# A change to a kernel

A Trainium2 kernel in raw Bass. Each change is traced through the code before it is run; then its result is given, and at the end why.

## The inputs

From the reference program:

~~~python
kernel_name = 'mk_decoder_preln_d1_seqx_r4_21a4c3'
~~~

The reference program's inputs, by name, type and shape:

~~~text
x: float32 [16, 256, 512]
ctx_2048: float32 [16, 256, 512]
L0_attn_Wqkv: float32 [1536, 512]
L0_attn_bqkv: float32 [1536]
L0_attn_Wo: float32 [512, 512]
L0_attn_bo: float32 [512]
L0_xattn_ssm_kernel: float32 [32, 512]
L0_xattn_D: float32 [32]
L0_ffn_gate_w: float32 [8, 512]
L0_ffn_w1: float32 [8, 512, 2048]
L0_ffn_b1: float32 [8, 2048]
L0_ffn_w2: float32 [8, 2048, 512]
L0_ffn_b2: float32 [8, 512]
~~~

## The kernel

This version passes the check below. Parts that the changes do not touch are left out, as marked.

~~~python
from contextlib import ExitStack
import concourse.bass as bass
from concourse import mybir
F32 = mybir.dt.float32
F32R = mybir.dt.float32r
BF16 = mybir.dt.bfloat16
I32 = mybir.dt.int32
U32 = mybir.dt.uint32
ALU = mybir.AluOpType
ACT = mybir.ActivationFunctionType
AX = mybir.AxisListType
P = 128
B, T, C = 16, 256, 512
KT = C // P
# ... lines 15 to 21 left out
def view(ap, offset, dims):
    return bass.AP(tensor=ap.tensor, offset=ap.offset + offset, ap=[list(ap.ap[0])] + [list(d) for d in dims])
def ge(eng, sem, count):
    if isinstance(count, int) and count <= 0:
        return
    eng.wait_ge(sem, count)
# ... lines 28 to 50 left out
TAPW = C + P
KX = CI * B + 64
PAIR = 576
HALVES = ((0, 320), (320, 576))
POOL_LOW = 2
# ... lines 56 to 59 left out
        self.k, self.parity = k, parity
# ... lines 61 to 71 left out
def attention(nc, x, Wqkv, bqkv, Wo, bo, cos_t, sin_t, ssm_kernel, ssm_D, x_mid, taps_d):
    with ExitStack() as ctx:
        def sb(name, shape, dt=F32):
            return ctx.enter_context(nc.sbuf_tensor(name, shape, dt))
        def sem(name):
            return ctx.enter_context(nc.semaphore(name))
        w_stage = sb("w_stage", [P, 4, C])
        y_rows, x_res = w_stage[:, 0:NT, :], w_stage[:, NT:2 * NT, :]
        wT_hi, wT_lo = sb("wT_hi", [P, KT, 3 * C], F32R), sb("wT_lo", [P, KT, 3 * C], F32R)
        woT_hi, woT_lo = sb("woT_hi", [P, KT, C], F32R), sb("woT_lo", [P, KT, C], F32R)
        bias_qk, bias_v, bo_rows = sb("bias_qk", [P, 8]), sb("bias_v", [P, KT]), sb("bo_rows", [P, C])
# ... lines 83 to 85 left out
        x_in = sb("x_in", [P, NT, C])
# ... lines 87 to 103 left out
        const_loaded, x_loaded, res_loaded = sem("const_loaded"), sem("x_loaded"), sem("res_loaded")
# ... lines 105 to 107 left out
        zeroed, const_built = sem("zeroed"), sem("const_built")
# ... lines 109 to 126 left out
        taps = q_rot[0:CH, :, :, :].rearrange("p a b c -> p (a b c)")[:, 0:C]
        taps_backwards = view(taps, C - 1, [[-1, C]])
# ... lines 129 to 137 left out
        def _(sp):
# ... lines 139 to 151 left out
            def body(b0, b1, b2, b3):
                if b3:
                    row3 = sp.snap(b3.n)
                    ge(sp, x_mid_stored, b3.n * 32)
                    sp.dma_start(x_res, x[row3].rearrange("(t p) c -> p t c", p=P)).then_inc(res_loaded, 16)
# ... lines 157 to 177 left out
        def _(pool):
            pool.memset(taps_hi[:, C:TAPW].bitcast(F32), 0.0).then_inc(taps_zeroed, 1)
            pool.memset(taps_lo[:, C:TAPW].bitcast(F32), 0.0).then_inc(taps_zeroed, 1)
            pool.memset(ident[:], 0.0).then_inc(zeroed, 1)
            pool.memset(mask_b[:], 0.0).then_inc(zeroed, 1)
            pool.wait_ge(zeroed, 2)
            pool.affine_select(out=ident[:], in_=ident[:], compare_op=ALU.not_equal, fill=1.0, base=0,
                               pattern=[[-1, P]], channel_multiplier=1).then_inc(zeroed, 1)
            pool.affine_select(out=mask_b[:], in_=mask_b[:], compare_op=ALU.is_ge, fill=MASKED, base=0,
                               pattern=[[-1, P]], channel_multiplier=1).then_inc(const_built, 1)
            pool.wait_ge(zeroed, 3)
            pool.tensor_copy(ident_b[:], ident[:]).then_inc(const_built, 1)
# ... lines 190 to 196 left out
            pool.tensor_copy(taps_hi[:, 0:C], taps_backwards).then_inc(taps_built, 1)
            pool.wait_ge(taps_built, 2)
            pool.tensor_tensor(taps_lo[:, 0:C], taps_backwards, taps_hi[:, 0:C].bitcast(F32), ALU.subtract).then_inc(taps_built, 1)
# ... lines 200 to 207 left out
            def body(b0, b1, b2, b3):
                for s in range(12):
                    if s == 3 and b3:
                        pool.wait_ge(res_loaded, b3.n * 16 + 16)
                        bo_both = view(bo_rows[:], 0, [[0, NT], [1, C]])
# ... lines 213 to 229 left out
        def _(act):
# ... lines 231 to 233 left out
            for k in range(KT):
                src = bqkv[2 * C + k * P:2 * C + (k + 1) * P].rearrange("(p o) -> p o", o=1)
# ... lines 236 to 319 left out
        def _(dve):
            def norm_stats(b):
                dve.wait_ge(x_loaded, b.n * 16 + 16)
                for t in range(NT):
                    dve.bn_stats(stats[:, t, :], x_in[:, t, :]).then_inc(stats_chain, 1)
                for t in range(NT):
                    wait_apart(dve, stats_chain, b.n * 6 + (t + 1), dve_passed)
                    dve.bn_aggr(mean_var[:, t, :], stats[:, t, :]).then_inc(stats_chain, 1)
                dve.wait_ge(stats_chain, b.n * 6 + 4)
                dve.tensor_scalar(var_eps[:], mean_var[:, :, 1], EPS, None, ALU.add).then_inc(stats_chain, 1)
                dve.wait_ge(stats_chain, b.n * 6 + 5)
                dve.tensor_scalar(newt[:].bitcast(I32), var_eps[:].bitcast(I32), 1, None,
                                  ALU.logical_shift_right).then_inc(stats_chain, 1)
                dve.wait_ge(stats_chain, b.n * 6 + 6)
                dve.tensor_scalar(rstd[:].bitcast(I32), newt[:].bitcast(I32), -1.0, MAGIC,
                                  ALU.mult, ALU.add).then_inc(guess_done, 1)
            def norm_apply(b):
                dve.wait_ge(newton_done, b.n * NEWTON + NEWTON)
                for t in range(NT):
                    dve.tensor_scalar(x_in[:, t, :], x_in[:, t, :], mean_var[:, t, 0:1], rstd[:, t:t + 1],
                                      ALU.subtract, ALU.mult).then_inc(xn_done, 1)
            norm_stats(Batch(0, 0))
            for w in range(16):
# ... lines 343 to 345 left out
                dve.tensor_tensor(lo, src, hi.bitcast(F32), ALU.subtract).then_inc(w_lo_done, 1)
                if w == 2:
                    norm_apply(Batch(0, 0))
# ... lines 349 to 358 left out
            def p_low(b, u):
                dve.wait_ge(p_hi_done, b.n * 12 + (u + 1))
                ge(dve, pv_done, b.n * 12 + (u - 1))
                dve.tensor_tensor(p_lo[:, u % 2, :], t_bank[u % 2][:], p_hi[:, u % 2, :].bitcast(F32),
                                  ALU.subtract).then_inc(p_lo_done, 1)
# ... lines 364 to 372 left out
            def body(b0, b1, b2, b3):
                for s in range(12):
# ... lines 375 to 385 left out
                    if s in ROTATED and b1:
                        i = ROTATED.index(s)
                        dve.wait_ge(r_hi_done, b1.n * 4 + (i + 1))
                        dve.tensor_tensor(r_lo[:, i % 2, :], q_rot[:, i % 2].rearrange("p m t -> p (m t)"),
                                          r_hi[:, i % 2, :].bitcast(F32), ALU.subtract).then_inc(r_lo_done, 1)
                    if s in (1, 2) and b1:
                        dve.wait_ge(xt_hi_done, b1.n * 2 + s)
                        cols = slice((s - 1) * P, s * P)
                        dve.tensor_tensor(xT_lo[:, :, cols], bank[:].rearrange("p (k t) -> p k t", k=KT),
                                          xT_hi[:, :, cols].bitcast(F32), ALU.subtract).then_inc(xt_lo_done, 1)
# ... lines 396 to 405 left out
                    if s in (5, 7) and b3:
                        t = (s - 5) // 2
                        dve.wait_ge(yt_hi_done, b3.n * 2 + (t + 1))
                        for k in range(KT):
                            cols = slice(t * P, (t + 1) * P)
                            ins = dve.scalar_tensor_tensor(out=yT_lo[:, k, cols], in0=bank[:, k * P:(k + 1) * P],
                                                           scalar=bias_v[:, k:k + 1], in1=yT_hi[:, k, cols].bitcast(F32),
                                                           op0=ALU.add, op1=ALU.subtract)
                        ins.then_inc(yt_lo_done, 1)
                    if s in (3, 10) and b1:
# ... lines 416 to 418 left out
                        dve.tensor_tensor(vs[:, t, :, 1, :], bank[:].rearrange("p (h d) -> p h d", d=HD),
                                          vs[:, t, :, 0, :].bitcast(F32), ALU.subtract).then_inc(v_lo_done, 1)
                    if s == 3 and b0:
                        norm_stats(b0)
                    if s == 7 and b0:
                        norm_apply(b0)
# ... lines 425 to 432 left out
        def _(pe):
# ... lines 434 to 437 left out
            pe.wait_ge(zeroed, 3)
# ... lines 439 to 446 left out
            pe.wait_ge(const_built, 2)
# ... lines 448 to 503 left out
            def general(s, b1, b3):
# ... lines 505 to 513 left out
                if s in (2, 9) and b1:
# ... lines 515 to 520 left out
                    project_rows((xT_hi, xT_lo), (wT_hi, wT_lo), slice(t * P, (t + 1) * P), slice(2 * C, 3 * C), bank, v_done)
# ... lines 522 to 536 left out
                        pe.wait_ge(qk_out, b1.n * 4 + 1)
                    if not b1:
                        pe.wait_ge(x_mid_done, b3.n * 2)
                        pe.wait_ge(v_lo_done, 2 * B)
                        pe.wait_ge(yt_lo_done, b3.n * 2)
                    pe.wait_ge(y_done, b3.n * 4 + 4)
                    for k in range(KT):
                        ins = pe.transpose(bank[:, k * P:(k + 1) * P], y_rows[:, t, k * P:(k + 1) * P], ident[:])
                    ins.then_inc(yt_done, 1)
                if s in (10, 11) and b3:
                    t = s - 10
                    pe.wait_ge(yt_lo_done, b3.n * 2 + (t + 1))
                    if b1:
                        pe.wait_ge(qk_out, b1.n * 4 + (t + 3))
                    else:
                        pe.wait_ge(x_mid_done, b3.n * 2)
                    project_rows((yT_hi, yT_lo), (woT_hi, woT_lo), slice(t * P, (t + 1) * P), slice(0, C), bank, wo_done)
            def body(b0, b1, b2, b3):
                for s in range(12):
                    if b2:
                        scores(b2, s)
                    if s == 0 and b3:
                        turn_probs(b3, 11)
                    if s >= 1 and b2:
                        turn_probs(b2, s - 1)
                    general(s, b1, b3)
                    if s <= 1 and b3:
                        values(b3, s + 10)
                    if s >= 2 and b2:
                        values(b2, s - 2)
            schedule(pe, body)
def weight_dst(w_qkv, w_o, psum, w):
    if w < 8:
        dst = w_qkv[:, :, w * P:(w + 1) * P].rearrange("p k (d r) -> p k r d", r=GH)
        return dst, psum[w % 8][:].rearrange("p (k r d) -> p k r d", k=KT, r=GH)
    dst = w_qkv[:, :, w * P:(w + 1) * P] if w < 12 else w_o[:, :, (w - 12) * P:(w - 11) * P]
    return dst, psum[w % 8][:].rearrange("p (k o) -> p k o", k=KT)
def rotary_tables():
    import numpy as np
    half = HD // 2
    p = np.arange(half, dtype=np.float32)
    theta = np.power(np.float32(10000.0), -np.power(np.float32(2.0), p) / np.float32(HD)).astype(np.float32)
    angle = np.arange(1, T + 1, dtype=np.float32)[:, None] * theta
    freq = (np.arange(P) // GH) % half
    sign = np.where(np.arange(P) < P // 2, 1.0, -1.0).astype(np.float32)[:, None]
    return np.cos(angle).T[freq].copy(), np.sin(angle).T[freq] * sign
def backwards(rows):
    return view(rows, P - 1, [[P, KT], [-1, P]])
class Head:
    def __init__(self, k, parity):
        self.k, self.parity = k, parity
        self.n = k * 2 + parity
class Step:
    def __init__(self, k, parity):
        self.k, self.parity = k, parity
        self.n = k * 2 + parity
    def head(self, d):
        if isinstance(self.n, int) and not 0 <= self.n + d < CH:
            return None
        return Head(self.k + (self.parity + d) // 2, (self.parity + d) % 2)
def conv_schedule(body):
    def run(eng):
        for n in range(-3, 4):
            body(Step(n // 2, n % 2))
        with eng.Fori(2, 14) as i:
            body(Step(i, 0))
            body(Step(i, 1))
        for n in range(28, 35):
            body(Step(n // 2, n % 2))
    return run
def split_product(pe, out, lhs, rhs, first, last):
    pe.matmul(out, lhs[0], rhs[0], start=first, stop=False)
    pe.matmul(out, lhs[0], rhs[1], start=False, stop=False)
    return pe.matmul(out, lhs[1], rhs[0], start=False, stop=last)
def convolution(nc, x_mid, ctx_in, taps_d, gate_w, logits, x_out, zT_d):
    with ExitStack() as ctx:
        def sb(name, shape, dt=F32):
            return ctx.enter_context(nc.sbuf_tensor(name, shape, dt))
        def sem(name):
            return ctx.enter_context(nc.semaphore(name))
# ... lines 617 to 623 stand in the diff
        kT = sb("kT", [P, KT, KX])
        qT = [sb(f"qT{i}", [P, KT, KX]) for i in range(2)]
        pairs = [sb(f"pairs{i}", [P, KT, PAIR]) for i in range(2)]
        kv_hi, kv_lo = ([sb(f"kv_{w}{i}", [P, KT, PAIR], F32R) for i in range(2)] for w in ("hi", "lo"))
        terms = [sb(f"terms{i}", [P, KT, TERM]) for i in range(2)]
        acc = sb("acc", [P, KT, P])
        zT_hi, zT_lo = sb("zT_hi", [P, KT, P], F32R), sb("zT_lo", [P, KT, P], F32R)
        stats, mean_var = sb("conv_stats", [P, 2, 6]), sb("conv_mean_var", [P, 2, 2])
        var_eps, rstd, newt = sb("conv_var_eps", [P, 2]), sb("conv_rstd", [P, 2]), sb("conv_newt", [P, 2])
        minus_mean, shift = sb("minus_mean", [P, 2]), sb("shift", [P, 2])
        half_var, three_halves = sb("half_var", [P, 2]), sb("three_halves", [P, 1])
        psum = [ctx.enter_context(nc.psum_tensor(f"conv_bank{i}", [P, 512], F32)) for i in range(8)]
# ... lines 636 to 642 stand in the diff
                 "norm_cleared", "stats0_chain", "stats1_chain", "guess_chain", "guess_done", "newton_done", "shift_done",
# ... lines 644 to 649 stand in the diff
        @block.sync
        def _(sp):
            sp.dma_start(gate_rows[:], gate_w).then_inc(S["gate_loaded"], 16)
            def body(step):
                early, front, split, tail, out = (step.head(d) for d in (3, 2, 1, -1, -2))
                if tail:
                    h = sp.snap(tail.n)
                    ge(sp, S["out_done"], tail.n)
                    sp.dma_start(res_rows[:], mid_v[bass.ds(h * P, P), :]).then_inc(S["res_loaded"], 16)
                if split:
                    h = sp.snap(split.n)
                    ge(sp, S["conv_done"], split.n * 4 - 4)
                    for w, dst in ((0, taps_hi), (1, taps_lo)):
                        band = taps_d[w, h, :]
                        band = bass.AP(tensor=band.tensor, offset=band.offset, ap=[[1, P], [1, C]])
                        sp.dma_start(dst[split.parity][:].bitcast(F32), band).then_inc(taps_loaded[split.parity], 16)
                if early:
                    h = sp.snap(early.n)
                    ge(sp, S["ctx_turned"], early.n)
                    src = ctx_in[:, bass.ds(h * CI, CI), :].rearrange("b i c -> i b c")
# ... lines 670 to 677 stand in the diff
                    sp.dma_start(x_out[h], out_rows[:]).then_inc(S["out_stored"], 16)
                if out:
                    h = sp.snap(out.n)
                    sp.wait_ge(S["z_lo_done"], out.n + 1)
                    sp.dma_start(zT_d[0, h], zT_hi[:].bitcast(F32)).then_inc(S["z_stored"], 16)
                    sp.dma_start(zT_d[1, h], zT_lo[:].bitcast(F32)).then_inc(S["z_stored"], 16)
            conv_schedule(body)(sp)
            sp.wait_ge(S["out_stored"], 16 * CH)
            sp.wait_ge(S["z_stored"], 32 * CH)
        @block.gpsimd
        def _(pool):
            pool.memset(ident[:], 0.0).then_inc(S["zeroed"], 1)
            pool.wait_ge(S["zeroed"], 1)
            pool.affine_select(out=ident[:], in_=ident[:], compare_op=ALU.not_equal, fill=1.0, base=0,
# ... lines 692 to 702 stand in the diff
                    for j, (a, b) in enumerate(((5, 4), (7, 6), (5, 8), (5, 7))):
                        if j >= 2:
# ... lines 705 to 710 stand in the diff
                    ge(pool, S["kv_lo_done"], front.n - 1)
                    k, p = kT[:], pairs[front.parity][:]
                    row = [KX, KT]
                    pool.tensor_tensor(view(p, 0, [[PAIR, KT], [P, 2], [1, P]]), view(k, 0, [row, [0, 2], [1, P]]),
                                       view(k, 0, [row, [B, 2], [1, P]]), ALU.mult).then_inc(S["pairs_done"], 1)
                    pool.tensor_tensor(view(p, 320, [[PAIR, KT], [P, 2], [1, P]]), view(k, 0, [row, [0, 2], [1, P]]),
                                       view(k, 2 * B, [row, [B, 2], [1, P]]), ALU.mult).then_inc(S["pairs_done"], 1)
                    pool.tensor_tensor(view(p, 256, [[PAIR, KT], [1, 64]]), view(k, 0, [row, [1, 64]]),
                                       view(k, 64, [row, [1, 64]]), ALU.mult).then_inc(S["pairs_done"], 1)
            conv_schedule(body)(pool)
        @block.scalar
        def _(act):
            def newton(step):
                done, base = S["newton_done"], (step.n + 1) * NEWTON15
                act.wait_ge(S["guess_done"], step.n + 2)
                act.activation(newt[:], rstd[:], ACT.Square).then_inc(done, 1)
                for i in range(3):
                    act.wait_ge(done, base + 5 * i + 1)
                    for w in range(2):
                        act.activation(newt[:, w:w + 1], newt[:, w:w + 1], ACT.Identity, bias=three_halves[:],
                                       scale=half_var[:, w:w + 1]).then_inc(done, 1)
                    act.wait_ge(done, base + 5 * i + 3)
                    for w in range(2):
                        act.activation(rstd[:, w:w + 1], rstd[:, w:w + 1], ACT.Identity, scale=newt[:, w:w + 1]).then_inc(done, 1)
                    act.wait_ge(done, base + 5 * i + 5)
                    if i < 2:
                        act.activation(newt[:], rstd[:], ACT.Square).then_inc(done, 1)
                for w in range(2):
                    ins = act.activation(shift[:, w:w + 1], minus_mean[:, w:w + 1], ACT.Identity, scale=rstd[:, w:w + 1])
                ins.then_inc(S["shift_done"], 1)
            def norm_apply(step, w, out, rows, done):
                act.wait_ge(S["shift_done"], step.n + 2)
                act.activation(out, rows, ACT.Identity, bias=shift[:, w:w + 1], scale=rstd[:, w:w + 1]).then_inc(done, 1)
            def body(step):
                front, split, out, last = (step.head(d) for d in (2, 1, -2, -3))
                if split:
                    act.wait_ge(S["pairs_done"], split.n * 3 + 3)
                    ge(act, S["conv_done"], split.n * 4 - 4)
                    act.activation(kv_hi[split.parity][:], pairs[split.parity][:], ACT.Copy).then_inc(S["kv_hi_done"], 1)
                if front:
                    act.wait_ge(S["ctx_turned"], front.n + 1)
                    ge(act, S["pairs_done"], front.n * 3)
                    src = kT_bank[:].rearrange("p (k t) -> p k t", k=KT)
                    act.activation(kT[:, :, 0:P], src, ACT.Copy).then_inc(S["kT_out"], 1)
                    act.activation(kT[:, :, P:KX], src[:, :, 0:64], ACT.Copy).then_inc(S["kT_out"], 1)
                if split or out:
                    newton(step)
                if last:
                    at = last.n if isinstance(last.n, int) else act.snap(last.n)
                    act.wait_ge(S["logits_done"], last.n + 1)
                    act.activation(logits[:, bass.ds(at * CI, CI)], logit_bank[:, 0:CI], ACT.Copy).then_inc(S["logits_out"], 1)
                if out:
                    ge(act, S["z_turned"], out.n)
# ... lines 764 to 770 stand in the diff
                    ge(act, S["logits_done"], out.n)
                    act.activation(zT_hi[:], z_bank[:].rearrange("p (k t) -> p k t", k=KT), ACT.Copy).then_inc(S["z_hi_done"], 1)
                if split:
                    act.wait_ge(S["mid_turned"], split.n + 1)
                    ge(act, S["terms_done"], split.n * 4 - 4)
                    src = qT_bank[:].rearrange("p (k t) -> p k t", k=KT)
                    q = qT[split.parity]
                    act.activation(q[:, :, 0:P], src, ACT.Copy).then_inc(S["qT_out"], 1)
                    act.activation(q[:, :, P:KX], src[:, :, 0:64], ACT.Copy).then_inc(S["qT_out"], 1)
            conv_schedule(body)(act)
        @block.vector
        def _(dve):
            for t in terms:
                dve.memset(view(t[:], P, [[TERM, KT], [P + B, 4], [1, B]]), 0.0).then_inc(S["terms_zeroed"], 1)
                dve.memset(view(t[:], 8 * P + 64, [[TERM, KT], [1, 64]]), 0.0).then_inc(S["terms_zeroed"], 1)
            dve.wait_ge(S["gate_turned"], 1)
            src = z_bank[:, 0:KT * CI].rearrange("p (k e) -> p k e", k=KT)
            dve.tensor_copy(gateT_hi[:], src).then_inc(S["gate_split"], 1)
            dve.wait_ge(S["gate_split"], 1)
            dve.tensor_tensor(gateT_lo[:], src, gateT_hi[:].bitcast(F32), ALU.subtract).then_inc(S["gate_split"], 1)
            dve.memset(mean_var[:], 0.0).then_inc(S["norm_cleared"], 1)
            dve.memset(three_halves[:], 1.5).then_inc(S["norm_cleared"], 1)
            dve.wait_ge(S["norm_cleared"], 2)
            dve.wait_ge(S["terms_zeroed"], 4)
            def norm_stats(h, w, rows):
                dve.bn_stats(stats[:, w, :], rows).then_inc(stats_chain[w], 1)
            def norm_mean_var(h, w):
                wait_apart(dve, stats_chain[w], h.n * 2 + 1, S["dve_passed"])
                dve.bn_aggr(mean_var[:, w, :], stats[:, w, :]).then_inc(stats_chain[w], 1)
            def guess(step, n):
                chain, base = S["guess_chain"], step.n * 4 + 8
                front, split, tail, out = (step.head(d) for d in (2, 1, -1, -2))
                if n == 0:
                    if split:
                        dve.wait_ge(S["mid_normed"], split.n + 1)
                    if out:
                        dve.wait_ge(S["out_normed"], out.n + 1)
                    if front:
                        dve.wait_ge(stats_chain[0], front.n * 2 + 2)
                    if tail:
                        dve.wait_ge(stats_chain[1], tail.n * 2 + 2)
                    dve.tensor_scalar(var_eps[:], mean_var[:, :, 1], EPS, None, ALU.add).then_inc(chain, 1)
                    dve.tensor_scalar(minus_mean[:], mean_var[:, :, 0], -1.0, None, ALU.mult).then_inc(chain, 1)
                    dve.tensor_scalar(half_var[:], mean_var[:, :, 1], EPS, -0.5, ALU.add, ALU.mult).then_inc(chain, 1)
                elif n == 1:
                    dve.wait_ge(chain, base + 3)
                    dve.tensor_scalar(newt[:].bitcast(I32), var_eps[:].bitcast(I32), 1, None,
                                      ALU.logical_shift_right).then_inc(chain, 1)
                else:
                    dve.wait_ge(chain, base + 4)
                    dve.tensor_scalar(rstd[:].bitcast(I32), newt[:].bitcast(I32), -1.0, MAGIC,
                                      ALU.mult, ALU.add).then_inc(S["guess_done"], 1)
            def products(h, lb):
                ya, yb = y_bank[lb % 2]
                q, t = qT[h.parity][:, lb, :], terms[h.parity][:, lb, :]
                a, b = ya[:], yb[:]
                if lb == 0:
                    dve.wait_ge(S["qT_out"], h.n * 2 + 2)
                    ge(dve, S["acc_turned"], h.n - 1)
                dve.wait_ge(S["conv_done"], h.n * 4 + (lb + 1))
                two = [[P, 2], [1, P]]
                for out, y, m in (
                    (view(t, 0, [[P + B, 2], [1, P]]), view(a, 0, two), view(q, 0, [[0, 2], [1, P]])),
                    (view(t, 2 * (P + B), [[P + B, 2], [1, P]]), view(b, 0, two), view(q, 0, [[0, 2], [1, P]])),
                    (view(t, 5 * P, [[1, P]]), view(a, P, [[1, P]]), view(q, B, [[1, P]])),
                    (view(t, 6 * P, two), view(b, 0, two), view(q, 2 * B, [[B, 2], [1, P]])),
                    (view(t, 4 * P + 64, [[4 * P - 64, 2], [1, 64]]), view(a, 2 * P, [[0, 2], [1, 64]]), view(q, 0, [[64, 2], [1, 64]])),
                ):
                    ins = dve.tensor_tensor(out, y, m, ALU.mult)
                ins.then_inc(S["terms_done"], 1)
            def body(step):
                front, split, conv, tail, out = (step.head(d) for d in (2, 1, 0, -1, -2))
                if conv:
                    products(conv, 1)
                if tail:
                    dve.wait_ge(S["terms_done"], tail.n * 4 + 4)
                    ge(dve, S["acc_turned"], tail.n)
                    rows = view(terms[tail.parity][:], 0, [[TERM, KT], [1, P], [P, 4]])
                    dve.tensor_reduce(acc[:], rows, AX.X, ALU.add).then_inc(S["acc_done"], 1)
                if conv:
                    products(conv, 2)
                if split:
                    dve.wait_ge(S["kv_hi_done"], split.n + 1)
                    dve.tensor_tensor(kv_lo[split.parity][:, POOL_LOW:KT], pairs[split.parity][:, POOL_LOW:KT],
                                      kv_hi[split.parity][:, POOL_LOW:KT].bitcast(F32),
                                      ALU.subtract).then_inc(S["kv_lo_done"], 1)
# ... lines 857 to 864 stand in the diff
                    ge(dve, S["out_stored"], tail.n * 16)
                    ge(dve, S["out_normed"], tail.n)
                    rows, res = (t[:].rearrange("p (k c) -> p k c", k=KT) for t in (out_rows, res_rows))
                    dve.tensor_tensor(rows, backwards(out_bank[:]), res, ALU.add).then_inc(S["out_done"], 1)
                if front:
                    norm_mean_var(front, 0)
                if tail:
                    dve.wait_ge(S["out_done"], tail.n + 1)
                    norm_stats(tail, 1, out_rows[:])
                if out:
                    dve.wait_ge(S["z_hi_done"], out.n + 1)
                    dve.tensor_tensor(zT_lo[:], z_bank[:].rearrange("p (k t) -> p k t", k=KT), zT_hi[:].bitcast(F32),
                                      ALU.subtract).then_inc(S["z_lo_done"], 1)
                if tail:
                    norm_mean_var(tail, 1)
                if split:
                    products(split, 0)
                if front or tail:
                    guess(step, 0)
                if front or tail:
                    guess(step, 1)
                    guess(step, 2)
            conv_schedule(body)(dve)
        @block.tensor
        def _(pe):
            pe.wait_ge(S["gate_loaded"], 16)
            pe.wait_ge(S["const_built"], 1)
            for k in range(KT):
                ins = pe.transpose(z_bank[:, k * CI:(k + 1) * CI], gate_rows[:, k * P:(k + 1) * P], ident[0:CI, 0:CI])
            ins.then_inc(S["gate_turned"], 1)
            def turn(bank, rows, done):
                for k in range(KT):
                    ins = pe.transpose(bank[:, k * P:(k + 1) * P], rows[:, k * P:(k + 1) * P], ident[:])
                ins.then_inc(done, 1)
            def convolve(h, lb):
                if lb == 0:
                    pe.wait_ge(S["kv_lo0_done"], h.n + 1)
                    pe.wait_ge(S["kv_lo_done"], h.n + 1)
                    pe.wait_ge(taps_loaded[h.parity], h.k * 32 + 32)
                ge(pe, S["terms_done"], h.n * 4 + (lb - 1))
                for mb in range(lb + 1):
                    r = slice(C - (lb - mb + 1) * P, C - (lb - mb) * P)
                    hi, lo = taps_hi[h.parity][:, r], taps_lo[h.parity][:, r]
                    for bank, (c0, c1) in zip(y_bank[lb % 2], HALVES):
                        ins = split_product(pe, bank[:, 0:c1 - c0], (hi, lo),
                                            (kv_hi[h.parity][:, mb, c0:c1], kv_lo[h.parity][:, mb, c0:c1]),
                                            mb == 0, mb == lb)
                ins.then_inc(S["conv_done"], 1)
            def body(step):
                front, split, conv, tail, out, last = (step.head(d) for d in (2, 1, 0, -1, -2, -3))
                if conv:
                    convolve(conv, 1)
                if front:
                    pe.wait_ge(S["ctx_loaded"], front.n * 16 + 16)
                    ge(pe, S["kT_out"], front.n * 2)
                    turn(kT_bank, ctx_rows, S["ctx_turned"])
                if last:
                    pe.wait_ge(S["z_lo_done"], last.n + 1)
                    for k in range(KT):
                        ins = split_product(pe, logit_bank[:, 0:CI], (zT_hi[:, k, :], zT_lo[:, k, :]),
                                            (gateT_hi[:, k, :], gateT_lo[:, k, :]), k == 0, k == KT - 1)
                    ins.then_inc(S["logits_done"], 1)
                if conv:
                    convolve(conv, 2)
                if conv:
                    convolve(conv, 3)
                if tail:
                    pe.wait_ge(S["half_summed"], tail.n * 4 + 4)
                    pe.wait_ge(S["acc_done"], tail.n + 1)
                    ge(pe, S["out_done"], tail.n)
                    for k in range(KT):
                        t = terms[tail.parity][:, k]
                        for n, rows in enumerate((t[:, 5 * P:6 * P], acc[:, k])):
                            ins = pe.matmul(out_bank[:, k * P:(k + 1) * P], rows, ident[:], start=(n == 0), stop=(n == 1))
                    ins.then_inc(S["acc_turned"], 1)
                if out:
                    if isinstance(out.n, int) and out.n == 0:
                        pe.wait_ge(S["gate_split"], 2)
                    pe.wait_ge(S["out_normed"], out.n + 1)
                    ge(pe, S["logits_out"], out.n)
                    turn(z_bank, z_rows, S["z_turned"])
                if split:
                    pe.wait_ge(S["mid_normed"], split.n + 1)
                    ge(pe, S["qT_out"], split.n * 2)
                    turn(qT_bank, q_rows, S["mid_turned"])
                if split:
                    convolve(split, 0)
# ... lines 952 to 957 left out
def experts(nc, logits, x_d, zT_d, w1, b1, w2, b2, out):
    with ExitStack() as ctx:
        def sb(name, shape, dt=F32):
            return ctx.enter_context(nc.sbuf_tensor(name, shape, dt))
        def sem(name):
            return ctx.enter_context(nc.semaphore("moe_" + name))
        w1_hi, w1_lo = sb("w1_hi", [P, FT, KT, P], F32R), sb("w1_lo", [P, FT, KT, P], F32R)
        w2_hi, w2_lo = sb("w2_hi", [P, FT, C], F32R), sb("w2_lo", [P, FT, C], F32R)
        w1_stage, w2_stage = sb("w1_stage", [P, 2, KT, P]), sb("w2_stage", [P, 2, C])
# ... lines 967 to 969 left out
        x_rows = [sb(f"x_rows{i}", [P, TB, C]) for i in range(2)]
        b1_rows, b1_cols, b2_rows = sb("b1_rows", [FT, 2, P]), sb("b1_cols", [P, 2, FT]), sb("b2_rows", [P, 2, C])
# ... lines 972 to 980 left out
        const_built, routed, total_done, exp_done = sem("const_built"), sem("routed"), sem("total_done"), sem("exp_done")
# ... lines 982 to 1001 left out
        def _(sp):
            def load(e, k, parity):
# ... lines 1004 to 1008 left out
                for w, dst in ((0, z_hi), (1, z_lo)):
                    src = zT_d[w, bass.ds(blk, TB)].rearrange("t p k c -> p t (k c)")
                    sp.dma_start(dst[parity][:].rearrange("p t k c -> p t (k c)").bitcast(F32), src).then_inc(z_loaded[parity], 16)
                ge(sp, x_stored[parity], k * 16 if e == 0 else k * 16 * TB + (64 - 4 * 16 * TB))
                sp.dma_start(x_rows[parity][:], x_d[bass.ds(blk, TB)].rearrange("t p c -> p t c")).then_inc(x_loaded[parity], 16)
            def store(e, it, parity):
                at = it if isinstance(it, int) else sp.snap(it)
                if e == 0:
# ... lines 1017 to 1019 left out
                    sp.dma_start(x_d[bass.ds(blk, TB)].rearrange("t p c -> p t c"), x_rows[parity][:]).then_inc(x_stored[parity], 16)
                    return
                for t in range(TB):
# ... lines 1023 to 1025 left out
                    dst = out[:, bass.ds(pos, CI), :].rearrange("b i c -> i b c")
# ... lines 1027 to 1061 left out
        def _(pool):
            pool.memset(ident[:], 0.0).then_inc(const_built, 1)
            pool.wait_ge(const_built, 1)
            pool.affine_select(out=ident[:], in_=ident[:], compare_op=ALU.not_equal, fill=1.0, base=0,
                               pattern=[[-1, FT]], channel_multiplier=1).then_inc(const_built, 1)
# ... lines 1067 to 1075 left out
            for j in range(FT):
# ... lines 1077 to 1081 left out
                pool.tensor_tensor(w1_lo[:, j], w1_stage[:, j % 2], w1_hi[:, j].bitcast(F32), ALU.subtract).then_inc(w_high1, 1)
                pool.wait_ge(w_high1, 3 * j + 3)
                pool.tensor_tensor(w2_lo[:, j], w2_stage[:, j % 2], w2_hi[:, j].bitcast(F32), ALU.subtract).then_inc(w_ready, 1)
# ... lines 1085 to 1112 left out
        def _(dve):
# ... lines 1114 to 1140 left out
            dve.tensor_tensor(own[:], own[:], view(inv[:], 0, [[0, 2], [1, CH]]), ALU.subtract).then_inc(routed, 1)
# ... lines 1142 to 1150 left out
            def low_weights(j):
                for n, (hi, lo, stage) in enumerate(((w1_hi, w1_lo, w1_stage), (w2_hi, w2_lo, w2_stage))):
                    dve.wait_ge(w_high0, 2 * j + n + 1)
                    ins = dve.tensor_tensor(lo[:, j], stage[:, j % 2], hi[:, j].bitcast(F32), ALU.subtract)
# ... lines 1155 to 1158 left out
            def body(e, k, parity):
                it = k * 2 + parity
                for j in range(FT):
# ... lines 1162 to 1165 left out
                    dve.tensor_tensor(h_lo[:, j % 2, :], hid[:, j % 2, :], h_hi[:, j % 2, :].bitcast(F32),
                                      ALU.subtract).then_inc(h_low, 1)
                    if j == 3:
                        at = dve.snap(it * TB)
                        dve.tensor_copy(share_now[:], share[:].rearrange("p n t -> p (n t)")[:, bass.ds(at, TB)]).then_inc(share_out, 1)
# ... lines 1171 to 1186 left out
        def _(pe):
            pe.sem_inc(y_part, 2)
            pe.wait_ge(const_built, 2)
# ... lines 1190 to 1230 left out
def decoder_layer(nc, a, out):
    x_mid = nc.dram_tensor("x_mid", (T, B, C), F32, kind="Internal").ap()
    taps_d = nc.dram_tensor("taps_d", (2, CH, TAPW), F32, kind="Internal").ap()
    x_d = nc.dram_tensor("x_d", (CH, P, C), F32, kind="Internal").ap()
# ... lines 1235 to 1239 left out
def kernel(**inputs):
# ... lines 1241 to 1246 left out
    given.update(cos=cos_t, sin=sin_t)
# ... lines 1248 to 1251 left out
    out = nc.dram_tensor("out_0", (B, T, C), F32, kind="ExternalOutput").ap()
    decoder_layer(nc, args, out)
    return run(nc, [arrays], core_ids=[0]).results[0]["out_0"]
~~~

## The check

Each version is built for the chip and then run in the instruction-level simulator with its race detector on. The run must end, and the outputs must be finite and agree with the reference within bounds. A version can fail by a data race, a semaphore race, a deadlock, NaN or inf, wrong values, a read of memory that it has not written, or a refusal by the build. The simulator fills memory that was never written with NaN and refuses most reads of bytes that still belong to an earlier tile. The race detector takes semaphore waits and drains, with what follows from them, as order. Queue order serves between TensorE's matmuls and transposes, except in the row-tile case below; on another engine it does not order a compute instruction's write after an earlier compute instruction's read, whatever the distance. It also counts as data races, when nothing orders them, two engines on one PSUM bank and 32-partition quadrant, reads included; two matmuls from different row tiles of one tiling mode into one bank and quadrant; and two Pool instructions in which different Q7 cores both read or both write the same 16 partitions, the cores being counted from each operand's start partition. A wait on an engine's compute instruction covers its earlier compute instructions. Most reads of SBUF or PSUM bytes last written under another tensor's name are refused, padding included.

## Change 1, to the kernel above

~~~diff
--- before.py
+++ after.py
@@ -617,7 +617,8 @@
         ident = sb("conv_ident", [P, P])
         gate_rows = sb("gate_rows", [CI, C])
         gateT_hi, gateT_lo = sb("gateT_hi", [P, KT, CI], F32R), sb("gateT_lo", [P, KT, CI], F32R)
-        ctx_rows, mid_rows, res_rows = sb("ctx_rows", [P, C]), sb("mid_rows", [P, C]), sb("res_rows", [P, C])
+        ctx_rows, res_rows = sb("ctx_rows", [P, C]), sb("res_rows", [P, C])
+        mid_rows = [sb(f"mid_rows{i}", [P, C]) for i in range(2)]
         q_rows = sb("q_rows", [P, C])
         out_rows, z_rows = sb("out_rows", [P, C]), sb("z_rows", [P, C])
         taps_hi, taps_lo = ([sb(f"taps_{w}{i}", [P, C], F32R) for i in range(2)] for w in ("hi", "lo"))
@@ -636,7 +637,7 @@
         y_bank = (psum[0:2], psum[2:4])
         kT_bank, qT_bank, out_bank, z_bank = psum[4:8]
         logit_bank = z_bank
-        names = ("zeroed", "terms_zeroed", "const_built", "gate_loaded", "gate_turned", "gate_split", "ctx_loaded", "mid_loaded", "res_loaded",
+        names = ("zeroed", "terms_zeroed", "const_built", "gate_loaded", "gate_turned", "gate_split", "ctx_loaded", "res_loaded",
                  "ctx_turned", "kT_out", "mid_normed", "mid_turned", "qT_out", "pairs_done", "kv_hi_done", "kv_lo0_done", "kv_lo_done",
                  "conv_done", "terms_done", "half_summed", "acc_done", "acc_turned", "out_done", "out_normed",
                  "z_turned", "z_hi_done", "z_lo_done", "logits_done", "logits_out", "out_stored", "z_stored",
@@ -644,6 +645,7 @@
                  "dve_passed", "pool_passed")
         S = {nm: sem("conv_" + nm) for nm in names}
         taps_loaded = [sem(f"conv_taps_loaded{i}") for i in range(2)]
+        mid_loaded = [sem(f"conv_mid_loaded{i}") for i in range(2)]
         stats_chain = [S["stats0_chain"], S["stats1_chain"]]
         mid_v = x_mid.rearrange("s b c -> (s b) c")
         block = ctx.enter_context(nc.Block())
@@ -670,8 +672,8 @@
                     sp.dma_start(ctx_rows[:], src).then_inc(S["ctx_loaded"], 16)
                 if front:
                     h = sp.snap(front.n)
-                    ge(sp, S["mid_normed"], front.n)
-                    sp.dma_start(mid_rows[:], mid_v[bass.ds(h * P, P), :]).then_inc(S["mid_loaded"], 16)
+                    ge(sp, S["mid_normed"], front.n - 1)
+                    sp.dma_start(mid_rows[front.parity][:], mid_v[bass.ds(h * P, P), :]).then_inc(mid_loaded[front.parity], 16)
                 if tail:
                     h = sp.snap(tail.n)
                     sp.wait_ge(S["out_done"], tail.n + 1)
@@ -692,11 +694,6 @@
                                pattern=[[-1, P]], channel_multiplier=1).then_inc(S["const_built"], 1)
             def body(step):
                 front, split, tail = (step.head(d) for d in (2, 1, -1))
-                if split:
-                    pool.wait_ge(S["kv_hi_done"], split.n + 1)
-                    pool.tensor_tensor(kv_lo[split.parity][:, 0:POOL_LOW], pairs[split.parity][:, 0:POOL_LOW],
-                                       kv_hi[split.parity][:, 0:POOL_LOW].bitcast(F32),
-                                       ALU.subtract).then_inc(S["kv_lo0_done"], 1)
                 if tail:
                     pool.wait_ge(S["terms_done"], tail.n * 4 + 4)
                     t = terms[tail.parity]
@@ -705,6 +702,11 @@
                             pool.wait_ge(S["half_summed"], tail.n * 4 + j)
                         pool.tensor_tensor(t[:, :, a * P:(a + 1) * P], t[:, :, a * P:(a + 1) * P],
                                            t[:, :, b * P:(b + 1) * P], ALU.add).then_inc(S["half_summed"], 1)
+                if split:
+                    pool.wait_ge(S["kv_hi_done"], split.n + 1)
+                    pool.tensor_tensor(kv_lo[split.parity][:, 0:POOL_LOW], pairs[split.parity][:, 0:POOL_LOW],
+                                       kv_hi[split.parity][:, 0:POOL_LOW].bitcast(F32),
+                                       ALU.subtract).then_inc(S["kv_lo0_done"], 1)
                 if front:
                     pool.wait_ge(S["kT_out"], front.n * 2 + 2)
                     ge(pool, S["kv_lo0_done"], front.n - 1)
@@ -764,7 +766,7 @@
                     norm_apply(step, 1, z_rows[:], out_rows[:], S["out_normed"])
                 if split:
                     ge(act, S["mid_turned"], split.n)
-                    norm_apply(step, 0, backwards(q_rows[:]), mid_rows[:].rearrange("p (k c) -> p k c", k=KT), S["mid_normed"])
+                    norm_apply(step, 0, backwards(q_rows[:]), mid_rows[split.parity][:].rearrange("p (k c) -> p k c", k=KT), S["mid_normed"])
                 if out:
                     act.wait_ge(S["z_turned"], out.n + 1)
                     ge(act, S["z_stored"], out.n * 32)
@@ -857,8 +859,8 @@
                 if conv:
                     products(conv, 3)
                 if front:
-                    dve.wait_ge(S["mid_loaded"], front.n * 16 + 16)
-                    norm_stats(front, 0, mid_rows[:])
+                    dve.wait_ge(mid_loaded[front.parity], front.k * 16 + 16)
+                    norm_stats(front, 0, mid_rows[front.parity][:])
                 if tail:
                     dve.wait_ge(S["acc_turned"], tail.n + 1)
                     dve.wait_ge(S["res_loaded"], tail.n * 16 + 16)
~~~

### Trace

**Step 1. The diff, hunk by hunk.**
- Allocation: `mid_rows` becomes a list of two `[P, C]` fp32 buffers; `ctx_rows` and `res_rows` keep their shapes.
- Names: `"mid_loaded"` leaves the tuple, and `mid_loaded` becomes two semaphores, one per parity.
- SP: the wait before the mid load drops from `front.n` to `front.n - 1`; the destination and the semaphore go by `front.parity`.
- Pool: the low-part subtract (`kv_lo0_done`) moves from before the tail sums to after them, still ahead of the pair products.
- ACT: `norm_apply(step, 0, ...)` reads `mid_rows[split.parity]`.
- DVE: the wait becomes `mid_loaded[front.parity], front.k * 16 + 16`; `bn_stats` reads `mid_rows[front.parity]`.

**Step 2. Names, space, operand legality.** Every printed use of `mid_rows` (SP, ACT, DVE) is indexed. `S["mid_loaded"]` has no printed user left. The buffers add 2 KiB per partition. The large tensors are `kv_hi`/`kv_lo` 36 KiB, `pairs` 18 KiB, `terms` about 36 KiB if TERM is 9·128 (its line is left out), and taps 8 KiB, so the sum is near 130 KiB against about 208 KiB usable. Operand shapes and engines are unchanged. This closes.

**Step 3. Does the parity name the same buffer for producer and consumers?** `Step.head(d)` gives `Head(k + (parity + d)//2, (parity + d) % 2)`. Head 5 is front at step 3 (k=1, parity 1): k=2, parity 1. It is split at step 4 (k=2, parity 0): d=1 gives k=2, parity 1. In the loop, head n=2k+p always has parity p, and the index is a Python int even when k is symbolic. The buffer ACT reads is the one SP filled.

**Step 4. Do the load counts meet?** Head 0 (step -2): `mid_loaded[0]` goes to 16, and DVE waits 0·16+16. Head 1: `mid_loaded[1]` 16, wait 16. Head 2, k=1: 32, wait 32. Head 17 in the loop: k=8, ninth load of parity 1, 144, wait 144. Head 31: k=15, 256, wait 256. Every wait asks for the full count.

Could two loads of one semaphore be in flight, so that a mixture meets a wait? The load of head h+2 waits `mid_normed >= h+1`. That is the norm of head h, which comes after the DVE wait on head h's load (Step 5). The two loads in flight at most use different semaphores, which is what the Trainium skill's DMA page asks: one semaphore per slot in flight. No mixture is possible.

**Step 5. Is the overwrite of `mid_rows[p]` ordered after both readers?** At step s the load is for head s+2 and overwrites head s. It waits `mid_normed >= s+1`. `norm_apply` for head s runs at step s-1 and makes the count s+1. So the ACT read is done. Edges: fronts 0 and 1 have counts -1 and 0, which `ge` skips, and the buffers are fresh. Front 2 waits 1, front 31 waits 30, both reached.

The DVE reader is `bn_stats` of head s at step s-2. ACT's norm at step s-1 follows `newton(step)`, which waits `guess_done >= (s-1)+2 = s+1`. The guesses start at step -2, so the guess of step t makes t+3, and s+1 is the guess of step s-2. That guess waits `stats_chain[0] >= front.n * 2 + 2` with front = s, which covers `bn_stats` and `bn_aggr`. ACT's `shift_done >= step.n + 2` carries the order from the same block. Both readers are covered.

**Step 6. What did the stronger wait order silently on DVE?** Formerly DVE's `mid_loaded` wait at step s implied that the norm of head s+1 was finished. Later writes are checked without it.
- `stats[:, 0, :]` rewritten by `bn_stats` of head s+2, after `bn_aggr` of head s+1 read it: the guess of step s-1 has DVE wait `stats_chain[0] >= (s+1)*2+2`. Ordered.
- `mean_var[:, 0]` rewritten by `bn_aggr`, after three guess instructions read it: `dve.wait_ge(chain, base + 3)` of step s-1 covers all three. The body of `wait_apart` is left out, but its arguments are unchanged.
- `var_eps`, `minus_mean`, `half_var`, `rstd` rewritten by the guess, after ACT reads: the guess itself waits `mid_normed >= split.n+1` and `out_normed >= out.n+1`, both after the newton of that step.
- `out_rows`: own waits on `out_stored` and `out_normed`.
- `zT_lo`: `z_hi_done` follows ACT's waits on `z_stored` and `logits_done`.
- `terms` in `products(split, 0)`: `qT_out` and `acc_turned`.

Nothing leaned on the lost order.

**Step 7. SP instructions after the weaker wait.** The stores wait `out_done` and `z_lo_done`; the next step's loads of `res_rows`, the taps and `ctx_rows` wait `out_done`, `conv_done` and `ctx_turned`. Each is its buffer's own last reader. `conv_done >= split.n*4-4` is the end of head split.n-2, the same taps parity. Issuing earlier adds no wait, so it adds no cycle.

**Step 8. Pool move: is a cycle made?** At step s Pool now first waits `terms_done >= (s-1)*4+4`. That comes from `products(conv, 3)` of DVE step s-1, fed by `convolve(conv, 3)` of PE step s-1. Before that, head s-1's `convolve(split, 0)` ran at PE step s-2, needing `kv_lo0_done >= s`, which Pool gives at step s-2. DVE's `kv_lo` at step s-1 needs `kv_hi_done`, which needs the pairs of Pool step s-2. Nothing there needs Pool step s. The moved subtract is needed by `convolve(split, 0)` at the end of PE step s; PE's earlier wait `half_summed` is served before it. First trips: step -1 has split 0 and no tail; step 1 has tail 0. Last: step 32 has tail 31 and no split. No cycle.

**Step 9. Pool move: memory order.** The subtract reads `pairs[split.parity]` and writes rows 0:2 of `kv_lo`; the sums touch `terms` blocks 4 to 8, so they are disjoint. The sums' own wait on `terms_done` orders the DVE writers, and the reduce reads only blocks 0 to 3. The `kv_lo` overwrite is after PE readers by `kv_hi_done`, whose ACT instruction waits `conv_done >= split.n*4-4`.

The products write `pairs[front.parity]`; `kv_lo0_done >= front.n - 1 = s+1` is the subtract of head s at step s-1, and `kv_lo_done` covers DVE. ACT's `kv_hi` read precedes that subtract. Did anyone use `half_summed` to stand for the subtract? PE waits `kv_lo0_done` explicitly, and ACT reaches it through `conv_done`. The operands all start at partition 0, so each Q7 core keeps its own 16 partitions.

**Step 10. PSUM.** No bank access moved in code. `qT_bank`, `kT_bank`, `out_bank`, `z_bank` and `y_bank` are each handed over by their own waits (`qT_out`, `kT_out`, `out_done`, `z_lo_done` and `logits_out`, `terms_done`), none through `mid_loaded`.

**Step 11. Weighing.** No fault was found. The riskiest new access is the DMA into `mid_rows[front.parity]` two heads ahead; `ge(sp, S["mid_normed"], front.n - 1)` closes it for ACT, and the guess's wait on `stats_chain[0]` carries it to DVE. The forecast is that the version passes.

Verdict before the run: it passes the check (chance of passing: 95 in 100).

### Result

The version passed the check.

## Why change 1 passed

A near version failed with a semaphore race:

~~~text
SemaphoreRace: SP (I-7918) increments semaphore 169:conv_mid_loaded from 16 to 32 and is not ordered after DVE (I-9061)'s wait for it >= 16, which can be met by SP (I-7913) (incremented it to 16) and also by this update: on hardware the wait may pass after either.
~~~

From that version to this one:

~~~diff
--- before.py
+++ after.py
@@ -638,5 +638,5 @@
         kT_bank, qT_bank, out_bank, z_bank = psum[4:8]
         logit_bank = z_bank
-        names = ("zeroed", "terms_zeroed", "const_built", "gate_loaded", "gate_turned", "gate_split", "ctx_loaded", "mid_loaded", "res_loaded",
+        names = ("zeroed", "terms_zeroed", "const_built", "gate_loaded", "gate_turned", "gate_split", "ctx_loaded", "res_loaded",
                  "ctx_turned", "kT_out", "mid_normed", "mid_turned", "qT_out", "pairs_done", "kv_hi_done", "kv_lo0_done", "kv_lo_done",
                  "conv_done", "terms_done", "half_summed", "acc_done", "acc_turned", "out_done", "out_normed",
@@ -646,4 +646,5 @@
         S = {nm: sem("conv_" + nm) for nm in names}
         taps_loaded = [sem(f"conv_taps_loaded{i}") for i in range(2)]
+        mid_loaded = [sem(f"conv_mid_loaded{i}") for i in range(2)]
         stats_chain = [S["stats0_chain"], S["stats1_chain"]]
         mid_v = x_mid.rearrange("s b c -> (s b) c")
@@ -673,5 +674,5 @@
                     h = sp.snap(front.n)
                     ge(sp, S["mid_normed"], front.n - 1)
-                    sp.dma_start(mid_rows[front.parity][:], mid_v[bass.ds(h * P, P), :]).then_inc(S["mid_loaded"], 16)
+                    sp.dma_start(mid_rows[front.parity][:], mid_v[bass.ds(h * P, P), :]).then_inc(mid_loaded[front.parity], 16)
                 if tail:
                     h = sp.snap(tail.n)
@@ -859,5 +860,5 @@
                     products(conv, 3)
                 if front:
-                    dve.wait_ge(S["mid_loaded"], front.n * 16 + 16)
+                    dve.wait_ge(mid_loaded[front.parity], front.k * 16 + 16)
                     norm_stats(front, 0, mid_rows[front.parity][:])
                 if tail:
~~~

The easiest place to break is the relaxed wait `ge(sp, S["mid_normed"], front.n - 1)`. For heads 0 and 1 its counts are -1 and 0, which `ge` skips, so both mid loads can be in flight together. The loads of heads 1 and 2, and of heads 2 and 3, can overlap likewise. From head 3 on, SP's `sp.wait_ge(S["out_done"], tail.n + 1)` after each mid load holds back the next one until DVE has passed its wait on that load.

The near version already had two buffers and this wait, but one semaphore. Its message says the increment of `conv_mid_loaded` from 16 to 32 is not ordered after DVE's wait for at least 16, so either increment can meet that wait. The pair is likely the loads of heads 0 and 1. The message gives the rule; the Trainium skill's page on DMA gives the chip's reason: the engines of one DMA finish independently, so a second DMA's early increments can fill the count. The page asks for one semaphore per in-flight slot.

Here `.then_inc(mid_loaded[front.parity], 16)` and `dve.wait_ge(mid_loaded[front.parity], front.k * 16 + 16)` split the counts. The next increment of parity 0 is head 2's load, which waits `mid_normed` >= 1. That norm follows ACT's `shift_done`, the guess, `stats_chain[0]`, and so DVE's wait on head 0's load. The same chain orders the overwrite of the buffer after `bn_stats` and after ACT's read.

The trace in hindsight. Step 4 decided it: it asked whether two loads of one semaphore can be in flight and closed that with the `mid_normed` wait; step 5 supplied the chain through the guess to DVE. The near run confirms that a shared count fails. Step 6 is wrong in one detail: ACT never reads `var_eps`, whose reader is DVE's own shift in `guess`, ordered by the waits on `guess_chain`. Step 2's size of `terms` assumed the left-out TERM, and step 6 leaned on the unseen body of `wait_apart`. The pass settles, for the checker, the Pool move and the order lost on DVE; on a chip neither was run.

To carry over. When a DMA buffer is doubled and its reuse wait relaxed by one head, check that each buffer also has its own completion semaphore, and that the next load's increment of that semaphore is ordered after the consumer's wait for the previous one, or after the increments which that wait counts.
